# A change to a kernel

A Trainium2 kernel in Tile for eight cores. Each change is traced through the code before it is run; then its result is given, and at the end why.

## The inputs

From the reference program:

~~~python
kernel_name = 'mk_xattn_ffn_d2_seqx_r4_66ac8f'
~~~

The reference program's inputs, by name, type and shape, before any split over the cores:

~~~text
x: bfloat16 [2, 1024, 256]
ctx_1024: bfloat16 [2, 64, 256]
L0_xattn_W_q: bfloat16 [256, 256]
L0_xattn_W_k: bfloat16 [256, 256]
L0_xattn_W_v: bfloat16 [256, 256]
L0_xattn_W_fc: bfloat16 [256, 256]
L0_ffn_gate_w: bfloat16 [8, 256]
L0_ffn_experts_gate_up: bfloat16 [8, 704, 256]
L0_ffn_experts_down: bfloat16 [8, 256, 352]
L0_ffn_shared_gate_w: bfloat16 [704, 256]
L0_ffn_shared_up_w: bfloat16 [704, 256]
L0_ffn_shared_down_w: bfloat16 [256, 704]
L0_ffn_shared_expert_gate_w: bfloat16 [1, 256]
L1_xattn_Wq: bfloat16 [256, 256]
L1_xattn_bq: bfloat16 [256]
L1_xattn_Wk: bfloat16 [256, 256]
L1_xattn_bk: bfloat16 [256]
L1_xattn_Wv: bfloat16 [256, 256]
L1_xattn_bv: bfloat16 [256]
L1_xattn_Wo: bfloat16 [256, 256]
L1_xattn_bo: bfloat16 [256]
L1_ffn_Wr: bfloat16 [8, 256]
L1_ffn_A: bfloat16 [8, 64, 256]
L1_ffn_Bw: bfloat16 [8, 256, 64]
~~~

## The kernel

This version passes the check below.

~~~python
from concourse import mybir
import concourse.bass as bass
from concourse.masks import make_identity
AF = mybir.ActivationFunctionType
OP = mybir.AluOpType
BF = mybir.dt.bfloat16
F32 = mybir.dt.float32
AX = mybir.AxisListType
ET = mybir.EngineType
D = 256
E = 8
NI = 704
LNEXP = "natural_log_exp_and_others"
def input_shard_spec():
    return {
        "x": ("core_a", ("core_b", "hbm"), None),
        "ctx_1024": ("core_a", None, None),
    }
def kernel(tc, ins, outs):
    nc = tc.nc
    with (
        tc.sbuf_pool(name="w", bufs=1) as W,
        tc.sbuf_pool(name="t", bufs=2) as T,
        tc.psum_pool(name="big", bufs=5) as PB,
        tc.psum_pool(name="sm", bufs=2) as PS,
        tc.psum_pool(name="acc", bufs=1) as PA,
        tc.manual_schedule(engines={ET.PE, ET.Activation, ET.DVE, ET.Pool, ET.SP}),
    ):
        Kern(tc, ins, outs, W, T, PB, PS, PA).run()
class Kern:
    def __init__(self, tc, ins, outs, W, T, PB, PS, PA):
        self.tc, self.nc, self.ins, self.out = tc, tc.nc, ins, outs[0]
        self.W, self.T, self.PB, self.PS, self.PA = W, T, PB, PS, PA
    def sm(self, shape, dt=F32):
        return self.PS.tile(shape, dt, name="sm", tag="sm")
    def big(self, shape, dt=F32):
        return self.PB.tile(shape, dt, name="big", tag="b")
    def loads(self):
        nc, W, ins = self.nc, self.W, self.ins
        act, sp, pool, dve = nc.scalar, nc.sync, nc.gpsimd, nc.vector
        self.x0 = [W.tile([128, D], BF, name=f"x0_{t}") for t in range(2)]
        for t in range(2):
            act.dma_start(out=self.x0[t][:], in_=ins["x"][0, 128 * t:128 * t + 128, :])
        act.preload_act_table_set(LNEXP)
        self.ctxT = W.tile([128, 2, 64], BF, name="ctxT")
        sp.dma_start_transpose(out=self.ctxT[:], in_=ins["ctx_1024"][0])
        def wT(name, key):
            t = W.tile([128, 2, 256], BF, name=name)
            sp.dma_start_transpose(out=t[:], in_=ins[key][:, :])
            return t
        self.wk0 = wT("wk0", "L0_xattn_W_k")
        self.wq0 = wT("wq0", "L0_xattn_W_q")
        self.wv0 = wT("wv0", "L0_xattn_W_v")
        self.wo0 = wT("wo0", "L0_xattn_W_fc")
        self.warm = W.tile([128, 512], BF, name="warm")
        dve.memset(self.warm[:], 0.0)
        self.eps = W.tile([128, 1], F32, name="eps")
        dve.memset(self.eps[:], 1e-5)
        self.ident = W.tile([128, 128], BF, name="ident")
        make_identity(nc, self.ident[:])
        self.identf = W.tile([128, 128], F32, name="identf")
        make_identity(nc, self.identf[:])
        bsel = W.tile([128, 8, 2], F32, name="bsel")
        dve.memset(bsel[:], 0.0)
        dve.memset(bsel[0:1, 0:4, 0:1], 1.0)
        dve.memset(bsel[0:1, 4:8, 1:2], 1.0)
        self.e0 = W.tile([128, 2, 64], F32, name="e0")
        dve.tensor_copy(self.e0[:].unsqueeze(1), bsel[:, bass.ds(self.pid, 1), :].unsqueeze(3).broadcast_to([128, 1, 2, 64]))
        hm = W.tile([128, 8], BF, name="hmask")
        pool.memset(hm[:], 0.25)
        pool.affine_select(out=hm[:], in_=hm[:], compare_op=OP.is_ge, fill=0.0, base=0, pattern=[[-16, 8]], channel_multiplier=1)
        pool.affine_select(out=hm[:], in_=hm[:], compare_op=OP.is_ge, fill=0.0, base=15, pattern=[[16, 8]], channel_multiplier=-1)
        self.hm = hm
        self.mask2 = W.tile([128, 2], F32, name="mask2")
        dve.reduce_sum(self.mask2[:], hm[:].rearrange("p (j a) -> p a j", a=2), AX.X)
        self.sel4 = W.tile([128, 4], BF, name="sel4")
        dve.reduce_max(self.sel4[:], hm[:].rearrange("p (j a) -> p j a", a=2), AX.X)
        self.ones4 = W.tile([4, 1], BF, name="ones4")
        dve.memset(self.ones4[:], 1.0)
        self.vbd = []
        for l in range(2):
            vbd = W.tile([128, 8, 34], BF, name=f"vbd{l}")
            pool.memset(vbd[:], 0.0)
            pool.memset(vbd[0:64, :, 32:33], 1.0)
            pool.memset(vbd[64:128, :, 33:34], 1.0)
            self.vbd.append(vbd)
        gw = W.tile([9, 256], BF, name="gw")
        pool.dma_start(out=gw[0:8, :], in_=ins["L0_ffn_gate_w"][:, :])
        pool.dma_start(out=gw[8:9, :], in_=ins["L0_ffn_shared_expert_gate_w"][:, :])
        self.gw = gw
        self.sele = W.tile([128, 9 * 128], BF, name="sele")
        pool.memset(self.sele[:], 1.0)
        pool.affine_select(out=self.sele[:], in_=self.sele[:], compare_op=OP.is_ge, fill=0.0, base=0, pattern=[[1, 9 * 128]], channel_multiplier=-128)
        pool.affine_select(out=self.sele[:], in_=self.sele[:], compare_op=OP.is_ge, fill=0.0, base=127, pattern=[[-1, 9 * 128]], channel_multiplier=128)
        self.wTt = W.tile([128, 256], BF, name="wTt")
        dve.memset(self.wTt[:], 0.0)
        self.guT = W.tile([128, 2, E * NI], BF, name="guT")
        self.sgT = W.tile([128, 2, NI], BF, name="sgT")
        self.suT = W.tile([128, 2, NI], BF, name="suT")
        self.edT = [W.tile([128, 2, 512], BF, name=f"edT{i}") for i in range(4)]
        self.edL = [W.tile([128, 1, 1024], BF, name=f"edL{i}") for i in range(2)]
        self.sdT = W.tile([128, 5, 256], BF, name="sdT")
        self.sdL = W.tile([128, 1, 256], BF, name="sdL")
        gu_flat = ins["L0_ffn_experts_gate_up"].rearrange("e i f -> (e i) f")
        ed_flat = ins["L0_ffn_experts_down"].rearrange("e h i -> (e h) i")
        def gu(e, n):
            sp.dma_start_transpose(out=self.guT[:, :, e * NI:(e + n) * NI], in_=gu_flat[e * NI:(e + n) * NI, :])
        def ed(i):
            sp.dma_start_transpose(out=self.edT[i][:], in_=ed_flat[i * 512:(i + 1) * 512, 0:256])
        def edl(i):
            sp.dma_start_transpose(out=self.edL[i][:], in_=ed_flat[i * 1024:(i + 1) * 1024, 224:352])
        gu(0, 1), gu(1, 1), gu(2, 2), ed(0), edl(0), gu(4, 2), ed(1), gu(6, 2), ed(2)
        sp.dma_start_transpose(out=self.sgT[:], in_=ins["L0_ffn_shared_gate_w"][:, :])
        sp.dma_start_transpose(out=self.suT[:], in_=ins["L0_ffn_shared_up_w"][:, :])
        edl(1), ed(3)
        sp.dma_start_transpose(out=self.sdT[:], in_=ins["L0_ffn_shared_down_w"][:, 0:640])
        sp.dma_start_transpose(out=self.sdL[:], in_=ins["L0_ffn_shared_down_w"][:, 576:704])
    def loads1(self):
        nc, W, ins = self.nc, self.W, self.ins
        pool = nc.gpsimd
        def ld(name, shape, src):
            t = W.tile(shape, BF, name=name)
            pool.dma_start(out=t[:], in_=src)
            return t
        def wN(name, key):
            return ld(name, [128, 2, 256], ins[key][:, :].rearrange("(c p) o -> p c o", p=128))
        self.wk1 = wN("wk1", "L1_xattn_Wk")
        self.wv1 = wN("wv1", "L1_xattn_Wv")
        self.wq1 = wN("wq1", "L1_xattn_Wq")
        self.wo1 = wN("wo1", "L1_xattn_Wo")
        self.bq = ld("bq", [128, 2], ins["L1_xattn_bq"][:].rearrange("(c p) -> p c", p=128))
        self.bv = ld("bv", [128, 256], ins["L1_xattn_bv"][:].partition_broadcast(128))
        self.bo = ld("bo", [128, 256], ins["L1_xattn_bo"][:].partition_broadcast(128))
        self.wr = ld("wr", [8, 256], ins["L1_ffn_Wr"][:, :])
        self.An = ld("An", [128, 4, 256], ins["L1_ffn_A"].rearrange("(c e) r f -> (e r) c f", e=2))
        self.Bn = W.tile([128, 2, E, 64], BF, name="Bn")
        for c in range(2):
            pool.dma_start(out=self.Bn[:, c], in_=ins["L1_ffn_Bw"].rearrange("e (c p) r -> c p e r", p=128)[c])
        for i in range(2):
            pool.memset(self.edL[i][0:32], 0.0)
    def warmup(self, n):
        p = self.PA.tile([128, 512], F32, name="wrm", tag="acc")
        for _ in range(n):
            self.nc.tensor.matmul(p[:], self.warm[:, 0:128], self.warm[:], start=True, stop=True)
    def ctx_prep(self):
        dve, W = self.nc.vector, self.W
        ctxT = self.ctxT
        cm = W.tile([128, 2], F32, name="cm")
        dve.reduce_sum(cm[:], ctxT[:], AX.X)
        self.ctxc = W.tile([128, 2, 64], BF, name="ctxc")
        dve.scalar_tensor_tensor(self.ctxc[:], cm[:].unsqueeze(2).broadcast_to([128, 2, 64]), -1.0 / 64, ctxT[:], OP.mult, OP.add)
        self.ctxT2 = W.tile([128, 2, 2, 64], BF, name="ctxT2")
        dve.tensor_copy(self.ctxT2[:], ctxT[:].unsqueeze(2).broadcast_to([128, 2, 2, 64]))
    def ctx_k(self, l, wk):
        pe, dve = self.nc.tensor, self.nc.vector
        kp = self.sm([128, 2, 64])
        for c in range(2):
            for f in range(2):
                pe.matmul(kp[:, c], wk[:, f, 128 * c:128 * c + 128], self.ctxc[:, f, :], start=f == 0, stop=f == 1)
        kb = self.W.tile([128, 2, 2, 64], BF, name=f"kb{l}")
        dve.tensor_tensor(
            kb[:],
            kp[:].unsqueeze(2).broadcast_to([128, 2, 2, 64]),
            self.mask2[:].unsqueeze(1).unsqueeze(3).broadcast_to([128, 2, 2, 64]),
            OP.mult,
        )
        return kb
    def ctx_v(self, l, wv, bv):
        pe, dve, act = self.nc.tensor, self.nc.vector, self.nc.scalar
        vbd = self.vbd[l]
        vp = self.sm([128, 256])
        for f in range(2):
            pe.matmul(vp[:], self.ctxT2[:, f].rearrange("p a k -> p (a k)"), wv[:, f, :], start=f == 0, stop=f == 1)
        vv = vp[:].rearrange("p (t d) -> p t d", d=32)
        for a in range(2):
            r, cs = slice(64 * a, 64 * a + 64), slice(16 * a, 16 * a + 16)
            if bv is None:
                dve.tensor_copy(vbd[r, :, cs], vv[r, :, cs])
            else:
                bb = bv[:].rearrange("p (t d) -> p t d", d=32)
                dve.tensor_tensor(vbd[r, :, cs], vv[r, :, cs], bb[r, :, cs], OP.add)
        return vbd
    def ln_dve(self, S, x):
        dve, T = self.nc.vector, self.T
        S["x"] = x
        st = T.tile([128, 6], F32, name="st")
        S["mv"] = T.tile([128, 2], F32, name="mv")
        dve.bn_stats(st[:], x)
        dve.bn_aggr(S["mv"][:], st[:])
    def ln_act(self, S):
        act, T = self.nc.scalar, self.T
        ls = T.tile([128, 1], F32, name="ls")
        rs = S["rs"] = T.tile([128, 1], F32, name="rs", bufs=4)
        act.activation(ls[:], S["mv"][:, 1:2], AF.Ln, bias=self.eps[:])
        act.activation(rs[:], ls[:], AF.Exp, scale=-0.5)
    def ln_apply(self, S, name):
        xl = S["xl"] = self.T.tile([128, D], BF, name=name)
        self.nc.vector.tensor_scalar(xl[:], S["x"], S["mv"][:, 0:1], S["rs"][:], OP.subtract, OP.mult)
    def transpose2(self, x, name, eng):
        p = self.sm([128, 2, 128], BF)
        for c in range(2):
            self.nc.tensor.transpose(p[:, c], x[:, 128 * c:128 * c + 128], self.ident[:])
        o = self.T.tile([128, 2, 128], BF, name=name)
        eng(o[:], p[:])
        return o
    def at_q(self, S, wq, bq):
        pe = self.nc.tensor
        qp = self.sm([128, 2, 128])
        for c in range(2):
            for f in range(2):
                pe.matmul(qp[:, c], wq[:, f, 128 * c:128 * c + 128], S["xT"][:, f], start=f == 0, stop=f == 1)
        q = S["q"] = self.T.tile([128, 2, 128], BF, name="q")
        if bq is None:
            self.nc.vector.tensor_copy(q[:], qp[:])
        else:
            self.nc.vector.tensor_tensor(q[:], qp[:], bq[:].unsqueeze(2).broadcast_to([128, 2, 128]), OP.add)
    def at_s(self, S, kb):
        pe, act = self.nc.tensor, self.nc.scalar
        pT = S["pT"] = self.T.tile([128, 4, 2, 128], BF, name="pT")
        for j in range(4):
            r = slice(32 * j, 32 * j + 32)
            sT = self.big([128, 2, 128])
            for c in range(2):
                pe.matmul(sT[:, c], kb[r, c].rearrange("p a k -> p (a k)"), S["q"][r, c], start=True, stop=True)
            act.activation(pT[:, j], sT[:], AF.Exp)
    def bound_a(self, l, wq, bq):
        pe, dve, W = self.nc.tensor, self.nc.vector, self.W
        gp = self.sm([128, 2, 128])
        for c in range(2):
            for f in range(2):
                w = wq[:, f, 128 * c:128 * c + 128]
                pe.matmul(gp[:, c], w, w, start=f == 0, stop=f == 1)
        gm = self.gm = W.tile([128, 2, 128], BF, name=f"gm{l}")
        dve.tensor_tensor(
            gm[:].rearrange("p c (h d) -> p c h d", d=16),
            gp[:].rearrange("p c (h d) -> p c h d", d=16),
            self.hm[:].unsqueeze(1).unsqueeze(3).broadcast_to([128, 2, 8, 16]),
            OP.mult,
        )
        self.bsel = None
        if bq is not None:
            self.bsel = W.tile([128, 2, 4], BF, name=f"bsel{l}")
            dve.tensor_tensor(self.bsel[:], self.sel4[:].unsqueeze(1).broadcast_to([128, 2, 4]), bq[:].unsqueeze(2).broadcast_to([128, 2, 4]), OP.mult)
    def bound_b(self, l, kb):
        pe, dve, W = self.nc.tensor, self.nc.vector, self.W
        kf = kb[:].rearrange("p c a k -> p c (a k)")
        vp = self.sm([128, 2, 128])
        for c in range(2):
            pe.matmul(vp[:, c], self.gm[:, c], kf[:, c], start=True, stop=True)
        self.pr = W.tile([128, 2, 128], BF, name=f"pr{l}")
        dve.tensor_tensor(self.pr[:], vp[:], kf, OP.mult)
    def bound_c(self, l, kb):
        pe, dve, W = self.nc.tensor, self.nc.vector, self.W
        n = 1 if self.bsel is None else 2
        qd = self.sm([4, n, 256])
        pe.matmul(qd[:, 0], self.sel4[:], self.pr[:].rearrange("p c k -> p (c k)"), start=True, stop=True)
        mx = W.tile([4, 2], F32, name=f"mx{l}")
        if n == 2:
            for c in range(2):
                pe.matmul(qd[:, 1, 128 * c:128 * c + 128], self.bsel[:, c], kb[:, c].rearrange("p a k -> p (a k)"), start=True, stop=True)
        dve.reduce_max(mx[:, 0:1], qd[:, 0], AX.X)
        if n == 2:
            b2 = W.tile([4, 256], F32, name=f"b2{l}")
            self.nc.scalar.activation(b2[:], qd[:, 1], AF.Square)
            dve.reduce_max(mx[:, 1:2], b2[:], AX.X)
            dve.scalar_tensor_tensor(mx[:, 0:1], mx[:, 1:2], 32.0 / 8352.0, mx[:, 0:1], OP.mult, OP.add)
        over = self.over = W.tile([4, 1], BF, name=f"over{l}")
        dve.tensor_scalar(over[:], mx[:, 0:1], 6400.0 / 8352.0, None, OP.is_gt)
    def bound_d(self, l):
        pe, dve, W = self.nc.tensor, self.nc.vector, self.W
        cnt = self.sm([1, 1])
        pe.matmul(cnt[:], self.over[:], self.ones4[:], start=True, stop=True)
        fl = W.tile([1, 1], mybir.dt.int32, name=f"fl{l}")
        dve.tensor_copy(fl[:], cnt[:])
        self.fl = fl
    def load_flag(self):
        return self.nc.values_load(self.fl[0:1, 0:1], engines=[ET.PE, ET.Activation, ET.DVE], min_val=0, max_val=4)
    def at_safe(self, S, kb, vbd):
        pe, dve, act, T = self.nc.tensor, self.nc.vector, self.nc.scalar, self.T
        P = T.tile([128, 8, 128], BF, name="Psafe", bufs=1)
        for c in range(2):
            sp_ = self.big([128, 4, 128])
            for j in range(4):
                r = slice(32 * j, 32 * j + 32)
                pe.matmul(sp_[:, j], S["q"][r, c], kb[r, c].rearrange("p a k -> p (a k)"), start=True, stop=True)
            m = T.tile([128, 8], F32, name="msafe", bufs=1)
            dve.reduce_max(m[:], sp_[:].rearrange("p j (a k) -> p (j a) k", a=2), AX.X)
            d = T.tile([128, 8, 64], F32, name="dsafe", bufs=1)
            dve.tensor_tensor(d[:], sp_[:].rearrange("p j (a k) -> p (j a) k", a=2), m[:].unsqueeze(2).broadcast_to([128, 8, 64]), OP.subtract)
            act.activation(P[:, 4 * c:4 * c + 4].rearrange("p j k -> p (j k)"), d[:].rearrange("p h k -> p (h k)"), AF.Exp)
        for c in range(2):
            pp = self.big([128, 4, 128], BF)
            for j in range(4):
                pe.transpose(pp[:, j], P[:, 4 * c + j], self.ident[:])
            dve.tensor_copy(S["pT"][:, :, c], pp[:])
        o = S["o"]
        self.at_v(S, vbd, o)
    def at_v(self, S, vbd, o=None):
        pe, dve = self.nc.tensor, self.nc.vector
        np_ = self.sm([128, 8, 34])
        for j in range(4):
            for c in range(2):
                pe.matmul(np_[:, 4 * c + j], S["pT"][:, j, c], vbd[:, 4 * c + j], start=True, stop=True)
        rc = self.T.tile([128, 8, 2], F32, name="rc")
        dve.reciprocal(rc[:], np_[:, :, 32:34])
        if o is None:
            o = S["o"] = self.T.tile([128, D], BF, name="o")
        dve.tensor_tensor(
            o[:].rearrange("p (t a d) -> p t a d", a=2, d=16),
            np_[:, :, 0:32].rearrange("p t (a d) -> p t a d", d=16),
            rc[:].unsqueeze(3).broadcast_to([128, 8, 2, 16]),
            OP.mult,
        )
    def at_o(self, S, wo, res, name, dt=F32, x=None):
        pe, dve = self.nc.tensor, self.nc.vector
        fp = self.sm([128, D])
        for c in range(2):
            pe.matmul(fp[:], S["oT"][:, c], wo[:, c], start=c == 0, stop=c == 1)
        if x is None:
            x = self.W.tile([128, D], dt, name=name)
        dve.tensor_tensor(x[:], fp[:], res, OP.add)
        return x
    def router_prep(self):
        pe, dve, act, W = self.nc.tensor, self.nc.vector, self.nc.scalar, self.W
        gs = W.tile([9, 1], F32, name="gs")
        gcp = W.tile([9, 256], BF, name="gcp")
        act.activation(gcp[:], self.gw[:], AF.Copy, accum_out=gs[:])
        gc = W.tile([9, 256], F32, name="gc")
        dve.scalar_tensor_tensor(gc[:], gs[:].broadcast_to([9, 256]), -1.0 / D, self.gw[:], OP.mult, OP.add)
        self.gc = gc
    def router_prep2(self):
        pe, act, W, gc = self.nc.tensor, self.nc.scalar, self.W, self.gc
        gp = self.sm([128, 2, 16])
        for c in range(2):
            pe.transpose(gp[:, c, 0:9], gc[:, 128 * c:128 * c + 128], self.identf[0:9, 0:9])
        self.gT = W.tile([128, 2, 9], F32, name="gT")
        act.copy(self.gT[:], gp[:, :, 0:9])
    def router_t(self, S):
        p = self.sm([128, 2, 128])
        for c in range(2):
            self.nc.tensor.transpose(p[:, c], S["x1"][:, 128 * c:128 * c + 128], self.identf[:])
        S["x1Tp"] = p
    def router_tc(self, S):
        S["x1T"] = self.T.tile([128, 2, 128], F32, name="x1T")
        self.nc.scalar.copy(S["x1T"][:], S["x1Tp"][:])
    def router_mm(self, S, t):
        for f in range(2):
            self.nc.tensor.matmul(self.lp[:, t, 0:9], S["x1T"][:, f], self.gT[:, f], start=f == 0, stop=f == 1)
    def router_w(self, A, B):
        dve, act, T = self.nc.vector, self.nc.scalar, self.T
        lg = self.lg = T.tile([128, 2, 9], F32, name="lg")
        for t, S in ((0, A), (1, B)):
            dve.tensor_scalar(lg[:, t], self.lp[:, t, 0:9], S["rs"][:], None, OP.mult)
        m8 = T.tile([128, 2, 8], F32, name="m8")
        for t in range(2):
            dve.max(m8[:, t], lg[:, t, 0:8])
        d = T.tile([128, 2, 9], F32, name="dl")
        dve.tensor_copy(d[:, :, 8:9], lg[:, :, 8:9])
        dve.tensor_tensor(d[:, :, 0:8], lg[:, :, 0:8], m8[:, :, 0:1].broadcast_to([128, 2, 8]), OP.subtract)
        th = self.th = T.tile([128, 2, 9], F32, name="th")
        act.activation(th[:], d[:], AF.Tanh, scale=0.5)
        self.msk = T.tile([128, 2, 8], F32, name="msk")
        dve.tensor_tensor(self.msk[:], lg[:, :, 0:8], m8[:, :, 1:2].broadcast_to([128, 2, 8]), OP.is_ge)
    def router_w2(self, step):
        dve, T = self.nc.vector, self.T
        if step == 1:
            dve.tensor_tensor(self.w9[:, :, 0:8], self.e2[:], self.rc[:].unsqueeze(2).broadcast_to([128, 2, 8]), OP.mult)
            return
        th = self.th
        w9 = self.w9 = T.tile([128, 2, 9], BF, name="w9")
        a = T.tile([128, 2, 8], F32, name="ra")
        dve.tensor_scalar(a[:], th[:, :, 0:8], -1.0, 1.0, OP.mult, OP.add)
        dve.tensor_scalar(w9[:, :, 8:9], th[:, :, 8:9], 0.5, 0.5, OP.mult, OP.add)
        r = T.tile([128, 2, 8], F32, name="rr")
        dve.reciprocal(r[:], a[:])
        ex = T.tile([128, 2, 8], F32, name="ex")
        dve.scalar_tensor_tensor(ex[:], th[:, :, 0:8], 1.0, r[:], OP.add, OP.mult)
        sm = T.tile([128, 2], F32, name="smx")
        dve.reduce_sum(sm[:], ex[:], AX.X)
        e2 = T.tile([128, 2, 8], F32, name="e2")
        dve.tensor_tensor(e2[:], ex[:], self.msk[:], OP.mult)
        rc = T.tile([128, 2], F32, name="rcx")
        dve.reciprocal(rc[:], sm[:])
        self.e2, self.rc = e2, rc
    def router_b(self, k):
        pe, act = self.nc.tensor, self.nc.scalar
        if k == 0:
            wp = self.sm([9, 2, 128], BF)
            for t in range(2):
                pe.transpose(wp[:, t], self.w9[:, t], self.ident[:])
            act.copy(self.wTt[0:9], wp[:].rearrange("p t n -> p (t n)"))
            self.wB = self.W.tile([128, 9, 2, 128], BF, name="wB")
        n = 1 if k == 4 else 2
        bp = self.sm([128, 2, 256])
        for j in range(n):
            e = 2 * k + j
            pe.matmul(bp[:, j], self.sele[:, 128 * e:128 * e + 128], self.wTt[:], start=True, stop=True)
        act.copy(self.wB[:, 2 * k:2 * k + n].rearrange("p e t n -> p e (t n)"), bp[:, 0:n])
    def gu(self, S, g):
        self.gu_mm(S, g)
        self.gu_h(S, g)
    def gu_mm(self, S, g):
        pe, dve, act, T = self.nc.tensor, self.nc.vector, self.nc.scalar, self.T
        offs, soffs = [0, 128, 224], [0, 128, 256, 384, 512, 576]
        gps, ups = self.big([128, 3, 128]), self.big([128, 3, 128])
        for dst, up in ((gps, 0), (ups, 1)):
            for j in range(3):
                for f in range(2):
                    if g < 8:
                        o = g * NI + up * 352 + offs[j]
                        lw = self.guT[:, f, o:o + 128]
                    else:
                        o = soffs[3 * (g - 8) + j]
                        lw = (self.suT if up else self.sgT)[:, f, o:o + 128]
                    pe.matmul(dst[:, j], lw, S["x2T"][:, f], start=f == 0, stop=f == 1)
        sg = T.tile([128, 3, 128], BF, name="sg", bufs=4)
        act.activation(sg[:], gps[:], AF.Silu)
        S["gu", g] = sg, ups
    def gu_h(self, S, g):
        sg, ups = S.pop(("gu", g))
        hu = self.T.tile([128, 3, 128], BF, name="hu", bufs=8)
        dve = self.nc.vector
        dve.tensor_tensor(hu[:], sg[:], ups[:], OP.mult)
        S["hu", g] = hu
    def hw(self, S, g, eng):
        e = min(g, 8)
        hu = S.pop(("hu", g))
        eng.tensor_tensor(S["hT"][:, 3 * g:3 * g + 3], hu[:], self.wB[:, e:e + 1, S["t"]].broadcast_to([128, 3, 128]), OP.mult)
    def down(self, S, lo, hi):
        for i in range(lo, hi):
            g, j = divmod(i, 3)
            lh = S["hT"][:, i]
            if g < 8:
                c = slice(256 * (g % 2), 256 * (g % 2) + 256)
                rhs = self.edT[g // 2][:, j, c] if j < 2 else self.edL[g // 4][:, 0, 256 * (g % 4):256 * (g % 4) + 256]
            elif i < 29:
                rhs = self.sdT[:, i - 24]
            else:
                rhs, lh = self.sdL[64:128, 0], S["hT"][64:128, i]
            self.nc.tensor.matmul(S["acc"][:], lh, rhs, start=i == 0, stop=i == 29)
    def l1_prep(self, step):
        pe, dve, act, pool, W = self.nc.tensor, self.nc.vector, self.nc.scalar, self.nc.gpsimd, self.W
        if step == 0:
            self.kb1 = self.ctx_k(1, self.wk1)
            self.ctx_v(1, self.wv1, self.bv)
        elif step in (1, 2):
            if step == 1:
                self.BT = W.tile([128, 4, 256], BF, name="BT")
            bp = self.sm([128, 2, 256], BF)
            for c in range(2):
                for j in range(2):
                    e = 4 * (step - 1) + 2 * j
                    pe.transpose(bp[:, j, 128 * c:128 * c + 128], self.Bn[:, c, e:e + 2].rearrange("p e r -> p (e r)"), self.ident[:])
            act.copy(self.BT[:, 2 * step - 2:2 * step], bp[:])
        elif step == 30:
            self.sA = W.tile([128, 4], F32, name="sA")
            self.scr = W.tile([128, 256], BF, name="scr")
            for j in range(2):
                act.activation(self.scr[:], self.An[:, j], AF.Copy, accum_out=self.sA[:, j:j + 1])
        elif step == 31:
            sA, scr = self.sA, self.scr
            for j in range(2, 4):
                act.activation(scr[:], self.An[:, j], AF.Copy, accum_out=sA[:, j:j + 1])
            self.Ac = W.tile([128, 4, 256], BF, name="Ac")
            nA = W.tile([128, 4], F32, name="nA")
            pool.tensor_scalar(nA[:], sA[:], -1.0 / D, None, OP.mult)
            pool.tensor_tensor(self.Ac[:], self.An[:], nA[:].unsqueeze(2).broadcast_to([128, 4, 256]), OP.add)
            sw = W.tile([8, 1], F32, name="sw")
            act.activation(scr[0:8], self.wr[:], AF.Copy, accum_out=sw[:])
            nw = W.tile([8, 1], F32, name="nw")
            pool.tensor_scalar(nw[:], sw[:], -1.0 / D, None, OP.mult)
            self.wrc = W.tile([8, 256], F32, name="wrc")
            pool.tensor_tensor(self.wrc[:], self.wr[:], nw[:].broadcast_to([8, 256]), OP.add)
        elif step == 4:
            rp = self.sm([128, 2, 8])
            for c in range(2):
                pe.transpose(rp[:, c], self.wrc[:, 128 * c:128 * c + 128], self.identf[0:8, 0:8])
            self.wrT = W.tile([128, 2, 8], BF, name="wrT")
            act.copy(self.wrT[:], rp[:])
    def run(self):
        nc, tc, W, T = self.nc, self.tc, self.W, self.T
        pe, dve, act, pool, sp = nc.tensor, nc.vector, nc.scalar, nc.gpsimd, nc.sync
        self.pid = dve.partition_id()
        A, B = {"t": 0}, {"t": 1}
        TT = ((0, A), (1, B))
        self.loads()
        self.warmup(6)
        for t, S in TT:
            self.ln_dve(S, self.x0[t][:])
            self.ln_act(S)
        self.ctx_prep()
        for t, S in TT:
            self.ln_apply(S, "xl")
        A["xT"] = self.transpose2(A["xl"], "xT", act.copy)
        kb0 = self.ctx_k(0, self.wk0)
        B["xT"] = self.transpose2(B["xl"], "xT", act.copy)
        self.at_q(A, self.wq0, None)
        self.at_q(B, self.wq0, None)
        self.at_s(A, kb0)
        self.bound_a(0, self.wq0, None)
        self.router_prep()
        self.ctx_v(0, self.wv0, None)
        self.bound_b(0, kb0)
        self.at_s(B, kb0)
        self.bound_c(0, kb0)
        self.at_v(A, self.vbd[0])
        self.bound_d(0)
        self.at_v(B, self.vbd[0])
        flag0 = self.load_flag()
        for t, S in TT:
            S["oT"] = self.transpose2(S["o"], "oT", act.copy)
        for t, S in TT:
            S["x1"] = self.at_o(S, self.wo0, self.x0[t][:], f"x1_{t}")
        self.router_prep2()
        with tc.If(flag0 != 0):
            for t, S in TT:
                self.at_safe(S, kb0, self.vbd[0])
                S["oT"] = self.transpose2(S["o"], "oT", act.copy)
                self.at_o(S, self.wo0, self.x0[t][:], None, x=S["x1"])
        for t, S in TT:
            self.router_t(S)
            self.ln_dve(S, S["x1"][:])
        self.warmup(1)
        self.lp = self.sm([128, 2, 16])
        self.router_tc(A)
        self.ln_act(A)
        self.router_tc(B)
        self.ln_act(B)
        act.preload_act_table_set("silu_and_others")
        for t, S in TT:
            self.ln_apply(S, "xl")
        for t, S in TT:
            self.router_mm(S, t)
            S["x2T"] = self.transpose2(S["xl"], f"x2T{t}", dve.tensor_copy)
            S["hT"] = W.tile([128, 30, 128], BF, name=f"hT{t}")
        self.router_w(A, B)
        self.gu_mm(A, 0)
        self.gu_mm(B, 0)
        self.router_w2(0)
        self.gu_h(A, 0)
        self.router_w2(1)
        self.gu_h(B, 0)
        self.gu(A, 1)
        self.router_b(0)
        self.gu(B, 1)
        self.router_b(1)
        self.gu(A, 2)
        self.hw(A, 0, dve)
        self.router_b(2)
        self.hw(B, 0, dve)
        self.gu(B, 2)
        self.hw(A, 1, dve)
        self.router_b(3)
        self.gu(A, 3)
        self.hw(B, 1, dve)
        self.hw(A, 2, dve)
        self.router_b(4)
        self.gu(B, 3)
        self.loads1()
        A["acc"] = self.PA.tile([128, D], F32, name="accA", tag="acc")
        self.hw(B, 2, dve)
        for g in range(4, 9):
            self.down(A, 3 * (g - 4), 3 * (g - 3))
            self.gu(A, g)
            self.hw(A, g - 1, dve)
            if g == 8:
                self.down(A, 15, 18)
                self.gu(A, 9)
                self.hw(A, 8, dve)
                self.down(A, 18, 21)
            self.gu(B, g)
            self.hw(B, g - 1, pool if g < 8 else dve)
            if g == 8:
                self.hw(A, 9, dve)
            if g == 4:
                self.l1_prep(0)
                self.l1_prep(30)
            elif g == 5:
                self.bound_a(1, self.wq1, self.bq)
                self.l1_prep(31)
            elif g == 6:
                self.bound_b(1, self.kb1)
                self.l1_prep(1)
            elif g == 7:
                self.bound_c(1, self.kb1)
                self.l1_prep(2)
            else:
                self.bound_d(1)
        self.down(A, 21, 27)
        self.gu(B, 9)
        act.preload_act_table_set(LNEXP)
        self.hw(B, 8, dve)
        self.down(A, 27, 30)
        B["acc"] = self.big([128, D])
        def x2(S):
            x = S["x2"] = T.tile([128, D], F32, name="x2")
            dve.tensor_tensor(x[:], S["acc"][:], S["x1"][:], OP.add)
            xb = S["x2b"] = T.tile([128, D], F32, name="x2b")
            pool.tensor_tensor(xb[:], x[:], self.bo[:], OP.add)
            self.ln_dve(S, x[:])
        def resid(S):
            k = T.tile([128, 2], F32, name="k3")
            dve.tensor_scalar(k[:, 0:1], S["rs"][:], 1.0, None, OP.add)
            dve.tensor_scalar(k[:, 1:2], S["mv"][:, 0:1], S["rs"][:], -1.0, OP.mult, OP.mult)
            r = S["r"] = T.tile([128, D], F32, name="r")
            dve.tensor_scalar(r[:], S["x3"][:], k[:, 0:1], k[:, 1:2], OP.mult, OP.add)
        x2(A)
        self.ln_act(A)
        flag1 = self.load_flag()
        self.hw(B, 9, dve)
        self.ln_apply(A, "xl")
        self.down(B, 0, 12)
        A["xT"] = self.transpose2(A["xl"], "xT", act.copy)
        self.l1_prep(4)
        self.down(B, 12, 16)
        self.at_q(A, self.wq1, self.bq)
        self.down(B, 16, 20)
        self.at_s(A, self.kb1)
        self.down(B, 20, 28)
        self.at_v(A, self.vbd[1])
        with tc.If(flag1 != 0):
            self.at_safe(A, self.kb1, self.vbd[1])
        self.down(B, 28, 30)
        x2(B)
        A["oT"] = self.transpose2(A["o"], "oT", act.copy)
        self.ln_act(B)
        A["x3"] = self.at_o(A, self.wo1, A["x2b"][:], "x3_0", BF)
        rsB = B["rs"]
        self.ln_dve(A, A["x3"][:])
        self.ln_apply(B, "xl")
        A["x3T"] = self.transpose2(A["x3"], "x3T0", act.copy)
        self.ln_act(A)
        lp = self.sm([128, 8])
        for f in range(2):
            pe.matmul(lp[:], A["x3T"][:, f], self.wrT[:, f], start=f == 0, stop=f == 1)
        B["xT"] = self.transpose2(B["xl"], "xT", act.copy)
        lg = T.tile([128, 8], F32, name="lg1")
        dve.tensor_scalar(lg[:], lp[:], A["rs"][:], None, OP.mult)
        m8 = T.tile([128, 8], F32, name="m81")
        dve.max(m8[:], lg[:])
        nm = T.tile([128, 1], F32, name="nm1")
        dve.tensor_scalar(nm[:], m8[:, 0:1], -1.0, None, OP.mult)
        ex = T.tile([128, 8], F32, name="ex1")
        act.activation(ex[:], lg[:], AF.Exp, bias=nm[:])
        self.at_q(B, self.wq1, self.bq)
        sm = T.tile([128, 1], F32, name="sm1")
        ee = T.tile([128, 8], F32, name="ee1")
        dve.scalar_tensor_tensor(ee[:], lg[:], m8[:, 1:2], ex[:], OP.is_ge, OP.mult, accum_out=sm[:])
        rs = T.tile([128, 1], F32, name="rs1")
        dve.reciprocal(rs[:], sm[:])
        G = W.tile([128, 8], F32, name="G")
        Gall = W.tile([128, 8, 8], F32, name="Gall")
        dve.tensor_scalar(G[:], ee[:], rs[:], None, OP.mult)
        with tc.collective(replica_groups=[list(range(8))], shared_outs=[Gall[:]], sems=1) as cc:
            (recv,) = cc.sems
            cc.remote_dma_broadcast_einops(Gall[:], G[:], remote_sem=recv, repeat="R p f -> S p R f")
            cc.wait_inc(recv, 16, acquire=[Gall[:]])
        self.at_s(B, self.kb1)
        resid(A)
        self.at_v(B, self.vbd[1])
        with tc.If(flag1 != 0):
            self.at_safe(B, self.kb1, self.vbd[1])
        gcol = self.sm([128, 4])
        for a in range(2):
            for i in range(2):
                pe.matmul(gcol[64 * a:64 * a + 64], self.e0[:, i, 0:64], Gall[:, 4 * i, a:8:2], start=i == 0, stop=i == 1)
        gcs = W.tile([128, 4], F32, name="gcs")
        dve.tensor_copy(gcs[:], gcol[:])
        B["oT"] = self.transpose2(B["o"], "oT", act.copy)
        gB = W.tile([128, 4, 256], BF, name="gB")
        for j in range(4):
            dve.tensor_scalar(gB[:, j], self.BT[:, j], gcs[:, j:j + 1], None, OP.mult)
        wp_ = [self.big([128, 256]) for c in range(2)]
        for j in range(2):
            for c in range(2):
                pe.matmul(wp_[c][:], self.Ac[:, j, 128 * c:128 * c + 128], gB[:, j], start=j == 0, stop=j == 3)
        B["x3"] = self.at_o(B, self.wo1, B["x2b"][:], "x3_1", BF)
        for j in range(2, 4):
            for c in range(2):
                pe.matmul(wp_[c][:], self.Ac[:, j, 128 * c:128 * c + 128], gB[:, j], start=j == 0, stop=j == 3)
        weff = W.tile([128, 2, 256], BF, name="weff")
        for c in range(2):
            act.copy(weff[:, c], wp_[c][:])
        self.ln_dve(B, B["x3"][:])
        B["x3T"] = self.transpose2(B["x3"], "x3T1", act.copy)
        self.ln_act(B)
        every = [W.tile([128, 8, 256], BF, name=f"every{t}") for t in range(2)]
        y = [W.tile([128, D], BF, name=f"y{t}") for t in range(2)]
        with tc.collective(replica_groups=[list(range(8))], shared_outs=[e[:] for e in every], sems=2) as cc:
            for t, S in TT:
                yp = self.sm([128, D])
                for f in range(2):
                    pe.matmul(yp[:], S["x3T"][:, f], weff[:, f], start=f == 0, stop=f == 1)
                if t == 1:
                    resid(B)
                dve.scalar_tensor_tensor(y[t][:], yp[:], S["rs"][:], S["r"][:], OP.mult, OP.add)
                cc.remote_dma_broadcast_einops(every[t][:], y[t][:], remote_sem=cc.sems[t], repeat="R p f -> S p R f")
            for t in range(2):
                cc.wait_inc(cc.sems[t], 16, acquire=[every[t][:]])
        of = self.out[:, :, :].rearrange("b n d -> (b n) d").rearrange("(r t p) d -> p r t d", t=2, p=128)
        for t in range(2):
            sp.dma_start(out=of[:, :, t], in_=every[t][:])
~~~

## The check

Each version is built for the chip and then run in the instruction-level simulator with its race detector on. The run must end, and the outputs must be finite and agree with the reference within bounds. A version can fail by a data race, a semaphore race, a deadlock, NaN or inf, wrong values, a read of memory that it has not written, or a refusal by the build. The simulator fills memory that was never written with NaN and refuses most reads of bytes that still belong to an earlier tile. Tile gives a tile its slot at its first write; tiles of one tag take their slots in the order in which the code first writes them, while other ready work may be reordered; a deadlock over slots is found when the kernel is built.

## Change 1, to the kernel above

~~~diff
--- before.py
+++ after.py
@@ -277,22 +277,22 @@
         return self.nc.values_load(self.fl[0:1, 0:1], engines=[ET.PE, ET.Activation, ET.DVE], min_val=0, max_val=4)
     def at_safe(self, S, kb, vbd):
         pe, dve, act, T = self.nc.tensor, self.nc.vector, self.nc.scalar, self.T
-        P = T.tile([128, 8, 128], BF, name="Psafe", bufs=1)
-        for c in range(2):
-            sp_ = self.big([128, 4, 128])
-            for j in range(4):
-                r = slice(32 * j, 32 * j + 32)
-                pe.matmul(sp_[:, j], S["q"][r, c], kb[r, c].rearrange("p a k -> p (a k)"), start=True, stop=True)
-            m = T.tile([128, 8], F32, name="msafe", bufs=1)
-            dve.reduce_max(m[:], sp_[:].rearrange("p j (a k) -> p (j a) k", a=2), AX.X)
-            d = T.tile([128, 8, 64], F32, name="dsafe", bufs=1)
-            dve.tensor_tensor(d[:], sp_[:].rearrange("p j (a k) -> p (j a) k", a=2), m[:].unsqueeze(2).broadcast_to([128, 8, 64]), OP.subtract)
-            act.activation(P[:, 4 * c:4 * c + 4].rearrange("p j k -> p (j k)"), d[:].rearrange("p h k -> p (h k)"), AF.Exp)
-        for c in range(2):
-            pp = self.big([128, 4, 128], BF)
-            for j in range(4):
-                pe.transpose(pp[:, j], P[:, 4 * c + j], self.ident[:])
-            dve.tensor_copy(S["pT"][:, :, c], pp[:])
+        for j in range(4):
+            r = slice(32 * j, 32 * j + 32)
+            sp_ = self.big([128, 2, 128])
+            for c in range(2):
+                pe.matmul(sp_[:, c], S["q"][r, c], kb[r, c].rearrange("p a k -> p (a k)"), start=True, stop=True)
+            heads = sp_[:].rearrange("p c (a k) -> p (c a) k", a=2)
+            m = T.tile([128, 4], F32, name="msafe", bufs=1)
+            dve.reduce_max(m[:], heads, AX.X)
+            d = T.tile([128, 4, 64], F32, name="dsafe", bufs=1)
+            dve.tensor_tensor(d[:], heads, m[:].unsqueeze(2).broadcast_to([128, 4, 64]), OP.subtract)
+            P = T.tile([128, 2, 128], BF, name="Psafe", bufs=1)
+            act.activation(P[:].rearrange("p c k -> p (c k)"), d[:].rearrange("p h k -> p (h k)"), AF.Exp)
+            pp = self.big([128, 2, 128], BF)
+            for c in range(2):
+                pe.transpose(pp[:, c], P[:, c], self.ident[:])
+            dve.tensor_copy(S["pT"][:, j], pp[:])
         o = S["o"]
         self.at_v(S, vbd, o)
     def at_v(self, S, vbd, o=None):
~~~

### Trace

1. Only `at_safe` changes, in one hunk.
   - The two `for c` loops become one `for j in range(4)`.
   - `sp_` goes from `[128, 4, 128]` F32 to `[128, 2, 128]` F32, tag "b".
   - `heads` is a new view `p (c a) k`.
   - `m` goes from `[128, 8]` to `[128, 4]`, and `d` from `[128, 8, 64]` to `[128, 4, 64]`.
   - `P` goes from `[128, 8, 128]` to `[128, 2, 128]` and is now requested inside the loop, still with bufs=1.
   - `pp` goes from `[128, 4, 128]` BF to `[128, 2, 128]` BF, tag "b".
   - The write to `pT` goes from `[:, :, c]` to `[:, j]`.

2. Score matmuls, `pe.matmul(sp_[:, c], S["q"][r, c], kb[r, c].rearrange("p a k -> p (a k)"), start=True, stop=True)`. For j=0, r is partitions 0..31, the stationary operand is [32, 128 tokens], the moving operand is [32, 128], and the output is [128, 128]. For j=2, r is 64..95, and for j=3 it is 96..127. Both operands start on the same partition, at a multiple of 32. The output takes 512 B per c, so 1 KiB in one 2 KiB bank. Can the second `start=True` (c=1) destroy the c=0 result? The Trainium skill's PSUM page says that the first matmul of a group clears written bits over the bank and not data, and c=0 is already complete with `stop=True`. Nothing accumulates onto it later, so its data stands.

3. Do two row tiles meet in one bank? The same page says that TensorE writes from different row tiles of one tiling mode into one bank × quadrant collide. In the new loop both writes to one `sp_` use the same rows 32j..32j+31. The next j takes a new `sp_`, and two live tiles never share a bank. The old form put four row tiles into one bank, so the new form has less exposure here.

4. Head view. `heads` merges c (step 128) and a (step 64) into one axis of 4 with step 64, then k of 64. The merge is regular, since 2 × 64 = 128. Index 2c+a names head a of chunk c in column group j. `reduce_max` over k gives [128, 4], which matches `m`. The broadcast `m[:].unsqueeze(2)` becomes [128, 4, 64], which matches both `heads` and `d`. The subtract has one PSUM input and one SBUF input, as VectorE allows, and its output is F32 in SBUF.

5. Exp. `P[:].rearrange("p c k -> p (c k)")` has 256 elements per partition, and `d` as `(h k)` has 4 × 64 = 256. Element 64(2c+a)+k of `d` lands at P[c, 64a+k], so the column order is c, then (a k). All 256 columns are written before `pe.transpose(pp[:, c], P[:, c], self.ident[:])` reads them. The transpose reads BF and writes a BF tile, [128, 128] each, at an even unit-step run of 128 elements starting at byte 0 or 256. Every pair of 2-byte elements is therefore an aligned word.

6. Destination. `at_s` makes `pT` as `[128, 4, 2, 128]`, indexed j, c, token, with (a k) on partitions. `pp[:, c]` holds (a k) on partitions and tokens on the free axis. `dve.tensor_copy(S["pT"][:, j], pp[:])` copies [128, 2, 128] onto [128, 2, 128], so pT[:, j, c] takes chunk c of group j. The old code sent P index 4c+j to pT[:, j, c], which is the same map. After j=3 all eight (j, c) blocks are replaced. `at_v` then reads `S["pT"][:, j, c]` with `vbd[:, 4 * c + j]`, unchanged. No block is left as the unsafe exponent.

7. Could an early `pT` write overtake a reader? The earlier `at_v(A, ...)` matmuls read `pT` on PE, and the copy on DVE is a later write of the same tile, for which a wait is generated from the tile's accesses. The second `at_v` is called after the loop, so its reads depend on all four copies.

8. The bufs=1 tiles, tried for a slot cycle.
   - At j=0, PE runs two matmuls, DVE the max and the subtract, ACT the exp, PE two transposes, DVE the copy.
   - At j=1, PE's two matmuls need a bank only. DVE writes `m` after its own subtract has read the old one. DVE writes `d` after ACT's exp of j=0.
   - ACT writes `P` after PE's transposes of j=0, which stand before PE's j=1 matmuls in PE's order. The DVE copy of j=0 stands before j=1's max.
   - j=3 repeats this. Every wait points to an instruction earlier in the written order, and no engine's queue puts a later one ahead of it. No cycle forms.

9. Tag "b" has 5 slots. One call now requests eight tiles: sp_0, pp_0, …, sp_3, pp_3. In the `flag0` block both `at_safe` calls run, 16 tiles in all, with no other "b" tile in use: the `sT` tiles have been read by their exps, and `gu_mm` comes later. In the `flag1` block for A, `B["acc"]` is open because `down(B, 20, 28)` precedes and `down(B, 28, 30)` follows, which leaves 4 slots. The last `gps`/`ups` tiles were consumed by `gu(B, 9)`. For tile five of the call, sp_2, the slot of sp_0 comes free after DVE's subtract of j=0, which depends on nothing later. In B's block, `wp_` is not yet written and `x2(B)` has read the accumulator. The closing fact is that at most a pair of these tiles is needed to make progress, and 4 slots exist.

10. Could B's open accumulation lose its written bits to the new matmuls? The accumulator has its own bank, held until `x2(B)`, and the new tiles take other banks, so their clears do not reach it.

11. Waits removed with the old code: the old loop put PE's transposes of each chunk behind that chunk's exp. The new transposes read only this j's `P`, written by one exp, and that dependency is still on the tile. SBUF use falls: `Psafe` 2048 to 512 B, `dsafe` 2048 to 1024 B. `heads` is a Python view and shadows nothing.

12. Weighing. The layout, the softmax grouping, slots and engine rules all close. The riskiest new access is the single-buffered `P`, rewritten each j, and it closes on `pe.transpose(pp[:, c], P[:, c], ...)` preceding the next j's matmuls on PE, with the tile's release gating the next exp. If the safe path is not taken at run time, the values cannot change at all; if it is taken, the same numbers reach the same places. The forecast is that the version passes.

Verdict before the run: it passes the check (chance of passing: 95 in 100).

### Result

The version deadlocked.

~~~text
concourse.bass_interp.DeadlockException: Deadlock detected!
Tile big_1252 (needed by I-1251, BassTileConditionalBlock from kernel.py::621) is waiting for a slot of tag 'b' of pool 'big' (bufs=5); only 1 of that tag's slots is held (by big_1148), but this control-flow block can't start until as many are free as its body uses.
If the tiles on a line above must be live at the same time, raise bufs= for their tag or give some of them another tag.
Core 0, ins I-1316, InstMatmult from kernel.py::440 deadlocked waiting for instruction I-1251, BassTileConditionalBlock from kernel.py::621 to start in instruction I-1316
Core 0, ins I-1317, InstMatmult from kernel.py::440 deadlocked waiting for instruction I-1316, InstMatmult from kernel.py::440 to start in instruction I-1317
Core 0, ins I-1319, InstTensorTensor from kernel.py::597 deadlocked waiting for instruction I-1317, InstMatmult from kernel.py::440 to complete in instruction I-1319
Core 0, ins I-1319, InstTensorTensor from kernel.py::597 deadlocked waiting for instruction I-1251, BassTileConditionalBlock from kernel.py::621 to start in instruction I-1319
Core 0, ins I-1321, InstTensorTensor from kernel.py::599 deadlocked waiting for instruction I-1319, InstTensorTensor from kernel.py::597 to complete in instruction I-1321
Core 0, ins I-1324, InstBNStats from kernel.py::188 deadlocked waiting for instruction I-1319, InstTensorTensor from kernel.py::597 to complete in instruction I-1324
Core 0, ins I-1325, InstBNStatsAggregate from kernel.py::189 deadlocked waiting for instruction I-1324, InstBNStats from kernel.py::188 to complete in instruction I-1325
Core 0, ins I-1327, InstMatmult from kernel.py::202 deadlocked waiting for instruction I-1315, InstTensorTensor from kernel.py::308 to complete in instruction I-1327
Core 0, ins I-1327, InstMatmult from kernel.py::202 deadlocked waiting for instruction I-1317, InstMatmult from kernel.py::440 to start in instruction I-1327
Core 0, ins I-1327, InstMatmult from kernel.py::
~~~

## Trying a fix

The message says that the conditional block cannot start until as many tag "b" slots are free as its body uses; of 5, only `big_1148` holds one. `B["acc"] = self.big([128, D])` is written by `down(B, 0, 12)` and read by `x2(B)` after A's `flag1` block. Four slots remain. The old body asked for 2 `sp_` and 2 `pp`, four tiles. The loop over j asks for 4 and 4, which would occupy all 5. The block waits for the accumulator, whose remaining matmuls (I-1316, I-1317) wait for the block. `pp = self.big([128, 2, 128], BF)`, now requested four times, sets it off. A repair must hold the body to four "b" tiles. Moving `pp` to tag "sm", all of whose earlier tiles are already read, keeps the per-group form. The message is cut at its last line.

~~~diff
--- before.py
+++ after.py
@@ -290,5 +290,5 @@
             P = T.tile([128, 2, 128], BF, name="Psafe", bufs=1)
             act.activation(P[:].rearrange("p c k -> p (c k)"), d[:].rearrange("p h k -> p (h k)"), AF.Exp)
-            pp = self.big([128, 2, 128], BF)
+            pp = self.sm([128, 2, 128], BF)
             for c in range(2):
                 pe.transpose(pp[:, c], P[:, c], self.ident[:])
~~~

The body now uses four "b" tiles against four free slots, as the old one did. Tag "sm" gets four `pp` and then `np_` through 2 slots; each `pp` is freed by its DVE copy, which waits on nothing later. No "sm" tile stays open across any of the three blocks: `self.lp` and `gcol` are written after them, and the last router `lp` is read before B's. The risk is an overlooked "sm" holder, which looks small. Chance of passing: 93 in 100.

The patched version passed the check.

The run confirms that four "b" tiles and four `pp` in "sm" let the blocks start; the patch was not run on a chip. It cures the fault for the check and keeps the loop over j, but `pp` and `np_` now share 2 slots, and tag "b" has no spare slot at A's block. The forecast's "`self.lp` and `gcol` are written after them" is false for `self.lp`: it is written before both `flag1` blocks, and `router_w` has read it by then. Its "A repair must hold the body to four "b" tiles" is too strong: the message also offers another tag for some of the tiles, and moving `B["acc"]` out of tag "b" would leave that tag's 5 slots free at A's block; this was not tried.

## Why change 1 failed

The message's rule decides the case: a control-flow block "can't start until as many are free as its body uses". It is a rule about entry, so tiles that would be freed inside the body do not help. That the demand is capped at the tag's size is likely, since the `flag0` block got through with 16 requests on 5 slots, and in the patched version each `flag1` block got through with five "sm" requests on 2, though no printed line states it. Before the change, the body's four tiles exactly fitted the four free slots.

On a chip. The build stops while the instructions are being ordered, so no program exists and nothing reaches a chip.

The trace in hindsight. Step 9 went wrong. It counted correctly (eight tiles per call, four free slots while `B["acc"]` is open) and then closed with "at most a pair of these tiles is needed to make progress, and 4 slots exist". It let slots recycled inside the body count towards entering the block, as in straight-line code. A Tile `If` is scheduled as a discrete unit, and the message shows that it needs its slots free before it starts.

The printed code gave the needed sum. The margin was zero before the requests were doubled.

Step 8's "No cycle forms" examined engine queues and bufs=1 tiles, so it could not cover the block's entry. Step 12's claim that slots close fails with step 9, and its naming of the single-buffered `P` as the riskiest new access was wrong: the doubled requests for tag "b" were the risk. The layout steps 2, 4, 5 and 6 hold by the printed code. The patched version keeps the same arithmetic, but its pass tests those values only if the run took the safe path, which nothing printed shows.

To carry over. When a change adds tile requests inside a `tc.If` body, count the tag's requests in the body, capped (as is likely) at `bufs`, against `bufs` minus the tiles still held across the block by work written after it. Reuse from one loop trip to the next inside the body should not be counted as free room for entry.
